# First-pass operand split computed straight from xs and d_col, with the scaled_x staging buffer halved and the root computation moved ahead of the last transposed unit

A Trainium2 kernel in raw Bass, reviewed for correctness before it was run.

## The reference

~~~python
import numpy as np
import jax
import jax.numpy as jnp
def _softmax(x, axis=-1):
    return jax.nn.softmax(x, axis=axis)
def _gelu(x):
    return jax.nn.gelu(x, approximate=True)
def _silu(x):
    return jax.nn.silu(x)
def _sigmoid(x):
    return jax.nn.sigmoid(x)
def _layernorm(x, axis=-1, eps=1e-05):
    m = jnp.mean(x, axis=axis, keepdims=True)
    v = jnp.var(x, axis=axis, keepdims=True)
    return (x - m) / jnp.sqrt(v + eps)
def _scatter_add(tgt, idx, src, axis=0):
    return tgt.at[idx].add(src)
def _segment_sum(src, seg, n):
    return jax.ops.segment_sum(src, seg, n)
kernel_name = 'mk_adj_resnorm_d2_adj_r2_9cea06'
def setup_inputs(seed: int=0):
    np.random.seed(seed)
    _w = jnp.asarray
    def _rec_inputs():
        import jax
        import jax.numpy as jnp
        _gk = jax.random.key(seed)
        x = -9.806e-05 + 1 * jax.random.normal(jax.random.fold_in(_gk, 1), (4096, 128), jnp.float32)
        _w = (1.0 + jnp.arange(4096, dtype=jnp.float32)) ** (-0.5)
        _w = _w / _w.mean()
        _pij = jnp.clip(0.000976562 * _w[:, None] * _w[None, :], 0.0, 1.0)
        _a = jax.random.uniform(jax.random.fold_in(_gk, 2), (4096, 4096)) < _pij
        _a = jnp.logical_or(_a, jnp.eye(4096, dtype=bool))
        _af = _a.astype(jnp.float32)
        _af = _af * jax.random.uniform(jax.random.fold_in(_gk, 3), (4096, 4096), jnp.float32, 0.05, 1)
        adj = _af
        return (x, adj)
    x, adj = _rec_inputs()
    def _L0_gnn_setup():
        import jax, jax.numpy as jnp
        import numpy as np
        def _lap_mul(A, x):
            d = 1.0 / jnp.sqrt(jnp.sum(A, axis=-1))
            return d[:, None] * (A @ (d[:, None] * x))
        key = jax.random.key(seed)
        k1, k2, k3, k4, k5, k6 = jax.random.split(key, 6)
        N, D_IN, D_OUT = (2048, 128, 128)
        x = jax.random.normal(k1, (N, D_IN), dtype=jnp.float32)
        A = jax.random.uniform(k2, (N, N), dtype=jnp.float32)
        s1 = 1.0 / np.sqrt(D_IN)
        W1 = jax.random.uniform(k3, (D_IN, D_OUT), minval=-s1, maxval=s1, dtype=jnp.float32)
        b1 = jax.random.uniform(k4, (D_OUT,), minval=-s1, maxval=s1, dtype=jnp.float32)
        W2 = jax.random.uniform(k5, (D_IN, D_OUT), minval=-s1, maxval=s1, dtype=jnp.float32)
        b2 = jax.random.uniform(k6, (D_OUT,), minval=-s1, maxval=s1, dtype=jnp.float32)
        return {'x': x, 'A': A, 'W1': W1, 'b1': b1, 'W2': W2, 'b2': b2, 'sigma': 1, 'k': 4}
    _L0_gnn_all = _L0_gnn_setup()
    _L0_gnn_in = {k: v for k, v in _L0_gnn_all.items() if k in ('W1', 'b1', 'W2', 'b2')}
    del _L0_gnn_all
    def _L1_gnn_setup():
        import jax, jax.numpy as jnp
        import numpy as np
        N = 4096
        D = 128
        key = jax.random.key(seed)
        kx, ka, kw1, kw2 = jax.random.split(key, 4)
        x = jax.random.normal(kx, (N, D), dtype=jnp.float32)
        A = jax.random.uniform(ka, (N, N), dtype=jnp.float32)
        s = 0.05
        W1 = jax.random.normal(kw1, (D, D), dtype=jnp.float32) * s
        b1 = jnp.zeros((D,), dtype=jnp.float32)
        W2 = jax.random.normal(kw2, (D, D), dtype=jnp.float32) * s
        b2 = jnp.zeros((D,), dtype=jnp.float32)
        return {'x': x, 'A': A, 'W1': W1, 'b1': b1, 'W2': W2, 'b2': b2}
    _L1_gnn_all = _L1_gnn_setup()
    _L1_gnn_in = {k: v for k, v in _L1_gnn_all.items() if k in ('W1', 'b1', 'W2', 'b2')}
    del _L1_gnn_all
    return {'x': x, 'adj': adj, 'L0_gnn_W1': _L0_gnn_in['W1'], 'L0_gnn_b1': _L0_gnn_in['b1'], 'L0_gnn_W2': _L0_gnn_in['W2'], 'L0_gnn_b2': _L0_gnn_in['b2'], 'L1_gnn_W1': _L1_gnn_in['W1'], 'L1_gnn_b1': _L1_gnn_in['b1'], 'L1_gnn_W2': _L1_gnn_in['W2'], 'L1_gnn_b2': _L1_gnn_in['b2']}
def reference(x, adj, L0_gnn_W1, L0_gnn_b1, L0_gnn_W2, L0_gnn_b2, L1_gnn_W1, L1_gnn_b1, L1_gnn_W2, L1_gnn_b2):
    import jax
    import jax.numpy as jnp
    def _L0_gnn_ref(x, A, W1, b1, W2, b2, sigma, k):
        import jax, jax.numpy as jnp
        import numpy as np
        def _lap_mul(A, x):
            d = 1.0 / jnp.sqrt(jnp.sum(A, axis=-1))
            return d[:, None] * (A @ (d[:, None] * x))
        z = _lap_mul(A, x) @ W1 + b1
        z = jax.nn.leaky_relu(z, negative_slope=0.1)
        sq = jnp.sum(z * z, axis=-1)
        d2 = sq[:, None] + sq[None, :] - 2.0 * (z @ z.T)
        d2 = jnp.maximum(d2, 0.0)
        S = jnp.sqrt(d2 + 1e-10)
        S = jnp.exp(-S / (2.0 * sigma))
        order = jnp.argsort(-S, axis=-1)
        ranks = jnp.argsort(order, axis=-1)
        S = jnp.where(ranks < k, S, 0.0)
        A2 = S + A
        out = _lap_mul(A2, x) @ W2 + b2
        return out
    def _L1_gnn_ref(x, A, W1, b1, W2, b2):
        import jax, jax.numpy as jnp
        import numpy as np
        N = 4096
        D = 128
        h = jax.nn.relu(jnp.matmul(A, jnp.matmul(x, W1)) + b1)
        h = jax.nn.relu(jnp.matmul(A, jnp.matmul(h, W2)) + b2)
        return h
    x = _layernorm(x + _L0_gnn_ref(x, adj, L0_gnn_W1, L0_gnn_b1, L0_gnn_W2, L0_gnn_b2, 1, 4), axis=-1)
    x = _layernorm(x + _L1_gnn_ref(x, adj, L1_gnn_W1, L1_gnn_b1, L1_gnn_W2, L1_gnn_b2), axis=-1)
    return x
_drawn_inputs = setup_inputs
def setup_inputs(seed=0):
    import zlib
    import numpy as np
    out = dict(_drawn_inputs(seed))
    spreads = {'L1_gnn_b1': (0.0, 0.1), 'L1_gnn_b2': (0.0, 0.1)}
    factors = {}
    for name, (base, spread) in spreads.items():
        noise = np.random.default_rng([zlib.crc32(name.encode()), seed]).standard_normal(out[name].shape)
        drawn = base * np.exp(spread * noise) if base else spread * noise
        out[name] = jnp.asarray(drawn.astype(out[name].dtype))
    for name, factor in factors.items():
        out[name] = (out[name] * factor).astype(out[name].dtype)
    return out
~~~

## The kernel before

This version passed the check below.

~~~python
from contextlib import ExitStack
import concourse.bass as bass
from concourse import mybir
F32 = mybir.dt.float32
F32R = mybir.dt.float32r
BF16 = mybir.dt.bfloat16
U32 = mybir.dt.uint32
ALU = mybir.AluOpType
ACT = mybir.ActivationFunctionType
AX_X = mybir.AxisListType.X
P = 128
N = 4096
D = 128
NB = N // P
CW = 512
NC = N // CW
RB = CW // P
NU = 4
UB = NB // NU
UW = UB * CW
SB = 2
SUBS = NB // SB
SW = SB * CW
RING = 4
SPU = UB // SB
HB = 4
HW = HB * CW
QB = NB // 4
QW = QB * P
AHEAD = RING
NK = 4
TOP = 8
PASSES = 4
EPS_NORM = 1e-5
EPS_DIST = 1e-10
SLOPE = 0.1
def chunks(eng, body, stages, first_stages, first_prev):
    body(0, 0, first_stages, first_prev)
    with eng.Fori(0, NC // 2 - 1) as k:
        body(2 * k + 1, 1, stages, 2 * k)
        body(2 * k + 2, 0, stages, 2 * k + 1)
    body(NC - 1, 1, stages, NC - 2)
def run_stage(stages, s, prev, par):
    if stages and s in stages:
        for stage in stages[s]:
            stage(prev, par)
def build(nc, x, adj, w1, b1, w2, b2, w3, b3, w4, b4, out):
    ctx = ExitStack()
    with ctx:
        def sb(name, shape, dt=F32):
            return ctx.enter_context(nc.sbuf_tensor(name, shape, dt))
        def sem(name):
            return ctx.enter_context(nc.semaphore(name))
        adjT = nc.dram_tensor("adjT", [NC, P, NB * CW], F32, kind="Internal").ap()
        scaled_rows = nc.dram_tensor("scaled_rows", [N, D], F32, kind="Internal").ap()
        stream = sb("stream", [P, NU, UW])
        high = sb("high", [P, RING, SW], F32R)
        low = sb("low", [P, RING, SW], F32R)
        op_hi = [sb(f"op_hi{i}", [P, N], F32R) for i in range(2)]
        op_lo = [sb(f"op_lo{i}", [P, N], F32R) for i in range(2)]
        xs = sb("xs", [P, NB, D])
        work = sb("work", [P, 2, HW])
        tmp_a = sb("tmp_a", [P, CW])
        tmp_b = sb("tmp_b", [P, CW])
        tmp_c = sb("tmp_c", [P, CW])
        w_sb = sb("w_sb", [P, 4, D])
        b_col = sb("b_col", [P, 3])
        b2_all = sb("b2_all", [P, D])
        ident = sb("ident", [P, P])
        ones = sb("ones", [P, P])
        neg_half = sb("neg_half", [P, P])
        half = sb("half", [P, 1])
        minus_one = sb("minus_one", [P, 1])
        pick = sb("pick", [96, P], BF16)
        part = sb("part", [P, NU, NB])
        row_sum = sb("row_sum", [P, NB])
        root = sb("root", [P, NB])
        d_col = sb("d_col", [P, NB])
        sq_col = sb("sq_col", [P, NB])
        top_val = sb("top_val", [P, 2, TOP])
        top_idx = sb("top_idx", [P, 2, TOP], U32)
        near_val = sb("near_val", [P, NB, NK])
        near_idx = sb("near_idx", [P, NB, NK], U32)
        idx_now = sb("idx_now", [P, 2, NK], U32)
        s_sum = sb("s_sum", [P, NB])
        stats = sb("stats", [P, RB, 6])
        moments = sb("moments", [P, RB, 2])
        std = sb("std", [P, RB])
        rstd = sb("rstd", [P, RB])
        eps_norm = sb("eps_norm", [P, 1])
        eps_dist = sb("eps_dist", [P, 1])
        ps = ctx.enter_context(nc.psum_tensor("ps", [P, 8, CW], F32))
        rows = stream[:, 2:4, :]
        sq_row = work[0:96, 0, :].bitcast(BF16)
        scaled_x = work[:, 1, :].rearrange("p (s n) -> p s n", s=2)
        gath = work[:, 0, 0:2 * NK * D].rearrange("p (s k d) -> p s k d", s=2, k=NK)
        weighed = work[:, 0, 1024:1024 + NK * D].rearrange("p (k d) -> p k d", k=NK)
        paired = work[:, 0, 1536:1536 + 2 * D].rearrange("p (k d) -> p k d", k=2)
        t_rows = work[:, 1, 0:2 * RB * D].rearrange("p (s r d) -> p s r d", s=2, r=RB)
        op_hi_f = [t[:, :].bitcast(F32) for t in op_hi]
        op_lo_f = [t[:, :].bitcast(F32) for t in op_lo]
        high_f = high[:, :, :].bitcast(F32)
        consts_set = sem("consts_set")
        ident_zero = sem("ident_zero")
        passed = sem("passed")
        inputs_in = sem("inputs_in")
        unit_in = [sem(f"unit_in{q}") for q in range(NU)]
        turned = sem("turned")
        turned_out = sem("turned_out")
        turned_stored = [sem(f"turned_stored{i}") for i in range(2)]
        unit_summed = sem("unit_summed")
        sums_step = sem("sums_step")
        root_done = sem("root_done")
        scaled = sem("scaled")
        scaled_hi = sem("scaled_hi")
        scaled_lo = sem("scaled_lo")
        z_hi = sem("z_hi")
        z_lo = sem("z_lo")
        high_made = sem("high_made")
        low_made = sem("low_made")
        sub_used = sem("sub_used")
        t_joined = sem("t_joined")
        acc_taken = sem("acc_taken")
        diag_made = sem("diag_made")
        drow_ready = sem("drow_ready")
        drow_out = sem("drow_out")
        lin_ready = sem("lin_ready")
        lin_out = sem("lin_out")
        z_made = sem("z_made")
        squares_made = sem("squares_made")
        sq_ready = sem("sq_ready")
        sq_first = sem("sq_first")
        sq_rest = sem("sq_rest")
        sq_second = sem("sq_second")
        sq_stored = sem("sq_stored")
        gram_l_made = sem("gram_l_made")
        gram_ready = sem("gram_ready")
        gram_out = sem("gram_out")
        row_first = sem("row_first")
        row_second = sem("row_second")
        top_found = sem("top_found")
        idx_found = sem("idx_found")
        near_kept = sem("near_kept")
        near_step = sem("near_step")
        s_made = sem("s_made")
        scaled_stored = sem("scaled_stored")
        biased = sem("biased")
        idx_copied = sem("idx_copied")
        gathered = [sem(f"gathered{i}") for i in range(2)]
        pool_step = sem("pool_step")
        t_made = sem("t_made")
        out_lin = sem("out_lin")
        norm_step = sem("norm_step")
        var_ready = sem("var_ready")
        std_ready = sem("std_ready")
        x1_made = sem("x1_made")
        x1_kept = sem("x1_kept")
        x1_turned = sem("x1_turned")
        x1_turned_out = sem("x1_turned_out")
        feat_ready = sem("feat_ready")
        feat_hi = sem("feat_hi")
        feat_lo = sem("feat_lo")
        v_ready = sem("v_ready")
        v_hi = sem("v_hi")
        v_lo = sem("v_lo")
        h_turned = sem("h_turned")
        y_made = sem("y_made")
        y_stored = sem("y_stored")
        FREE = 2
        NORM = 3
        LOADS = 9
        block = ctx.enter_context(nc.Block())
        def bank(par):
            return ps[:, par, :]
        def fixed(eng):
            eng.sem_inc(passed, 1)
        def quarter(b, n=RB):
            return slice(b * n, b * n + n)
        @block.sync
        def _(sp):
            sp.dma_start(xs[:, :, :], x.rearrange("(b p) d -> p b d", p=P)).then_inc(inputs_in, 16)
            for i, w in enumerate((w1, w2, w3, w4)):
                sp.dma_start(w_sb[:, i, :], w).then_inc(inputs_in, 16)
            for i, b in enumerate((b1, b3, b4)):
                sp.dma_start(b_col[:, i:i + 1], b.rearrange("(p a) -> p a", a=1)).then_inc(inputs_in, 16)
            sp.dma_start(b2_all[:, :], b2.partition_broadcast(P)).then_inc(inputs_in, 16)
            def load_rows(c, q):
                src = adj[bass.ds(c * CW, CW), q * UB * P:(q + 1) * UB * P].rearrange("(r p) j -> p r j", p=P)
                sp.dma_start(stream[:, q, :].rearrange("p (r j) -> p r j", r=RB), src).then_inc(unit_in[q], 16)
            for q in range(NU):
                load_rows(0, q)
            with sp.Fori(1, NC) as c:
                for q in range(NU):
                    sp.wait_ge(turned, 8 * c + 2 * q - 6)
                    fixed(sp)
                    sp.wait_ge(unit_summed, 4 * c + q - 3)
                    fixed(sp)
                    load_rows(c, q)
            def load_turned(c, q):
                sp.dma_start(stream[:, q, :], adjT[c, :, q * UW:(q + 1) * UW]).then_inc(unit_in[q], 16)
            for i in range(2):
                sp.wait_ge(turned_stored[i], 16 * NU)
            for k in range(PASSES):
                for q in range(NU):
                    if k == 0:
                        sp.wait_ge(turned, 8 * NC - 6 + 2 * q)
                        sp.wait_ge(unit_summed, 4 * NC - 3 + q)
                    else:
                        sp.wait_ge(high_made, SUBS * NC * k + SPU * (q - 3))
                        sp.wait_ge(low_made, SUBS * NC * k + SPU * (q - 3))
                    if k == 1 and q == 2:
                        sp.wait_ge(idx_found, NB + FREE)
                    load_turned(0, q)
                if k == 0:
                    for i in range(2):
                        sp.wait_ge(turned_stored[i], 16 * NC * NU)
                with sp.Fori(1, NC) as c:
                    for q in range(NU):
                        sp.wait_ge(high_made, SUBS * c + (SUBS * NC * k + SPU * (q - 3)))
                        fixed(sp)
                        sp.wait_ge(low_made, SUBS * c + (SUBS * NC * k + SPU * (q - 3)))
                        fixed(sp)
                        load_turned(c, q)
        @block.tensor
        def _(pe):
            mm = nc.tensor.matmul
            pe.wait_ge(consts_set, 2)
            with pe.Fori(0, NC) as c:
                for q in range(NU):
                    pe.wait_ge(unit_in[q], 16 * c + 16)
                    for h in range(2):
                        pe.wait_ge(turned_out, 8 * c + (2 * q + h + 1))
                        for m in range(HB):
                            for r in range(RB):
                                at = r * UB * P + (h * HB + m) * P
                                last = nc.tensor.transpose(ps[:, HB * h + m, r * P:(r + 1) * P],
                                                           stream[:, q, at:at + P], ident[:, :])
                        last.then_inc(turned, 1)
            pe.wait_ge(turned_out, 8 * NC + FREE)
            def a_pass(k, op, operand_ready, stages, first_stages=None, before_end=None):
                def body(c, par, before, prev):
                    pe.wait_ge(acc_taken, c + (NC * k + 1))
                    for s in range(SUBS):
                        run_stage(before, s, prev, 1 - par)
                        if isinstance(c, int) and c == 0:
                            operand_ready(s)
                        n = SUBS * NC * k + s + 1
                        pe.wait_ge(high_made, SUBS * c + n)
                        for m in range(SB):
                            jb = s * SB + m
                            cols = slice(jb * P, (jb + 1) * P)
                            a_hi = high[:, s % RING, m * CW:(m + 1) * CW]
                            mm(bank(par), op_hi[op][:, cols], a_hi, start=jb == 0, stop=False)
                            mm(bank(par), op_lo[op][:, cols], a_hi, start=False, stop=False)
                        pe.wait_ge(low_made, SUBS * c + n)
                        for m in range(SB):
                            jb = s * SB + m
                            last = mm(bank(par), op_hi[op][:, jb * P:(jb + 1) * P],
                                      low[:, s % RING, m * CW:(m + 1) * CW], start=False,
                                      stop=jb == NB - 1 and before_end is None)
                        last.then_inc(sub_used, 1)
                    if before_end is not None:
                        before_end(c, par)
                chunks(pe, body, stages, first_stages, NC - 1)
            def finish(stages):
                for s in sorted(stages):
                    run_stage(stages, s, NC - 1, 1)
            def by_quarter(sem, first):
                def wait(s):
                    if s % (SUBS // 4) == 0:
                        pe.wait_ge(sem, first + s // (SUBS // 4) + 1)
                return wait
            def by_chunk(sem):
                def wait(s):
                    if s % (RB // SB) == 0:
                        pe.wait_ge(sem, s // (RB // SB) + 1)
                return wait
            def spread_d(b, par):
                pe.wait_ge(diag_made, b + 1)
                mm(ps[:, 2, :], ones[:, :], tmp_a[:, :], start=True, stop=True).then_inc(drow_ready, 1)
            def linear1(b, par):
                pe.wait_ge(acc_taken, b + (1 + FREE))
                mm(ps[:, 3, :], w_sb[:, 0, :], tmp_a[:, :], start=True, stop=True).then_inc(lin_ready, 1)
            def norms(b, par):
                pe.wait_ge(squares_made, b + 1)
                mm(ps[:, 4, :], neg_half[:, :], tmp_a[:, :], start=True, stop=True)
                for r in range(RB):
                    last = mm(ps[:, 5, r:r + 1], tmp_a[:, r * P:(r + 1) * P], half[:, :], start=True, stop=True)
                last.then_inc(sq_ready, 1)
            stages0 = {0: [spread_d], 4: [linear1], 9: [norms]}
            a_pass(0, 0, by_quarter(scaled_lo, 0), stages0)
            finish(stages0)
            pe.wait_ge(z_lo, NC)
            pe.wait_ge(sq_stored, NC)
            with pe.Fori(0, NB // 2) as k:
                for par in range(2):
                    pe.wait_ge(gram_l_made, 2 * k + (par + 1))
                    g_hi, g_lo = high[:, par, 0:P], high[:, par, P:2 * P]
                    for j in range(NC):
                        if j % (NC // 2) == 0:
                            pe.wait_ge(gram_out, 4 * k + (2 * par + j // (NC // 2) + 1))
                        cols = slice(j * CW, (j + 1) * CW)
                        mm(ps[:, j, :], g_hi, op_hi[1][:, cols], start=True, stop=False)
                        mm(ps[:, j, :], g_lo, op_hi[1][:, cols], start=False, stop=False)
                        mm(ps[:, j, :], g_hi, op_lo[1][:, cols], start=False, stop=False)
                        last = mm(ps[:, j, :], pick[:, :], sq_row[:, cols], start=False, stop=True)
                        if j % (NC // 2) == NC // 2 - 1:
                            last.then_inc(gram_ready, 1)
            pe.wait_ge(gram_out, 2 * NB + FREE)
            def add_neighbours(c, par):
                pe.wait_ge(t_made, 4 * c + 4)
                for r in range(RB):
                    last = mm(ps[:, par, r * P:(r + 1) * P], t_rows[:, par, r, :], ident[:, :],
                              start=False, stop=r == RB - 1)
                last.then_inc(t_joined, 1)
            def linear2(b, par):
                pe.wait_ge(acc_taken, b + (NC + 1 + FREE))
                for r in range(RB):
                    last = mm(ps[:, 2, r * P:(r + 1) * P], tmp_a[:, r * P:(r + 1) * P], w_sb[:, 1, :],
                              start=True, stop=True)
                last.then_inc(out_lin, 1)
            def turn_x1(b, par):
                pe.wait_ge(x1_made, b + 1)
                for r in range(RB):
                    last = nc.tensor.transpose(ps[:, 3, r * P:(r + 1) * P], tmp_b[:, r * P:(r + 1) * P], ident[:, :])
                last.then_inc(x1_turned, 1)
            def linear3(b, par):
                pe.wait_ge(x1_turned_out, b + 1)
                for r in range(RB):
                    last = mm(ps[:, 4, r * P:(r + 1) * P], tmp_c[:, r * P:(r + 1) * P], w_sb[:, 2, :],
                              start=True, stop=True)
                last.then_inc(feat_ready, 1)
            stages1 = {2: [linear2], 9: [turn_x1], 11: [linear3]}
            a_pass(1, 0, by_quarter(scaled_lo, 4), stages1, None, add_neighbours)
            def linear4(b, par):
                pe.wait_ge(acc_taken, b + (2 * NC + 1 + FREE))
                for r in range(RB):
                    last = mm(ps[:, 2, r * P:(r + 1) * P], tmp_a[:, r * P:(r + 1) * P], w_sb[:, 3, :],
                              start=True, stop=True)
                last.then_inc(v_ready, 1)
            stages2 = {2: [linear4]}
            a_pass(2, 1, by_chunk(feat_lo), stages2, stages1)
            def turn_h(b, par):
                pe.wait_ge(acc_taken, b + (3 * NC + 1 + FREE))
                for r in range(RB):
                    last = nc.tensor.transpose(ps[:, 3, r * P:(r + 1) * P], tmp_a[:, r * P:(r + 1) * P], ident[:, :])
                last.then_inc(h_turned, 1)
            stages3 = {2: [turn_h]}
            a_pass(3, 0, by_chunk(v_lo), stages3, stages2)
            finish(stages3)
        @block.scalar
        def _(act):
            act_fn = nc.scalar.activation
            for freed in (turned_out, gram_out, acc_taken):
                act.sem_inc(freed, FREE)
            def turn_unit(c, q):
                for h in range(2):
                    if not (isinstance(c, int) and c == 0 and q == 0):
                        act.wait_ge(turned_stored[h], 64 * c + 16 * q)
                    act.wait_ge(turned, 8 * c + (2 * q + h + 1))
                    act_fn(work[:, h, :].rearrange("p (m i) -> p m i", m=HB),
                           ps[:, h * HB:(h + 1) * HB, :], ACT.Copy).then_inc(turned_out, 1)
                    act.wait_ge(turned_out, 8 * c + (2 * q + h + 1 + FREE))
                    act.dma_start(adjT[c, :, q * UW + h * HW:q * UW + (h + 1) * HW], work[:, h, :]
                                  ).then_inc(turned_stored[h], 16)
            for q in range(NU):
                turn_unit(0, q)
            with act.Fori(1, NC) as c:
                for q in range(NU):
                    turn_unit(c, q)
            act.wait_ge(sums_step, 1)
            act_fn(root[:, :], row_sum[:, :], ACT.Sqrt).then_inc(root_done, 1)
            def a_pass(k, stages, first_stages, first_prev):
                def body(c, par, before, prev):
                    for s in range(SUBS + 1):
                        run_stage(before, s, prev, 1 - par)
                        if s == SUBS:
                            break
                        if s % SPU == 0:
                            act.wait_ge(unit_in[s // SPU], 16 * c + 16 * (NC * (k + 1) + 1))
                        if not (k == 0 and isinstance(c, int) and c == 0 and s < RING):
                            act.wait_ge(sub_used, SUBS * c + (SUBS * NC * k + s + 1 - RING))
                        act_fn(high[:, s % RING, :], stream[:, s // SPU, (s % SPU) * SW:(s % SPU + 1) * SW],
                               ACT.Copy).then_inc(high_made, 1)
                chunks(act, body, stages, first_stages, first_prev)
            def finish(stages):
                for s in sorted(stages):
                    run_stage(stages, s, NC - 1, 1)
            def scaled_high(n, q):
                act.wait_ge(scaled, q + (4 * n + 1))
                fixed(act)
                src = scaled_x[:, q % 2, :] if isinstance(q, int) else scaled_x[:, 1, :]
                act_fn(op_hi[0][:, bass.ds(q * QW, QW)], src, ACT.Copy).then_inc(scaled_hi, 1)
            def keep_drow(b, par):
                act.wait_ge(drow_ready, b + 1)
                act_fn(tmp_b[:, :], ps[:, 2, :], ACT.Copy).then_inc(drow_out, 1)
            def add_b1(b, par):
                act.wait_ge(lin_ready, b + 1)
                act_fn(tmp_b[:, :], ps[:, 3, :], ACT.Identity, bias=b_col[:, 0:1]).then_inc(lin_out, 1)
            def squares(b, par):
                act.wait_ge(z_made, b + 1)
                fixed(act)
                act_fn(tmp_a[:, :], tmp_c[:, :], ACT.Square).then_inc(squares_made, 1)
                act_fn(op_hi[1][:, bass.ds(b * CW, CW)], tmp_c[:, :], ACT.Copy).then_inc(z_hi, 1)
            def first_row(b, par):
                act.wait_ge(sq_ready, b + 1)
                fixed(act)
                act_fn(sq_row[:, bass.ds(b * CW, CW)], ps[0:96, 4, :], ACT.Copy).then_inc(sq_first, 1)
            def second_row(b, par):
                act.wait_ge(sq_rest, b + 1)
                fixed(act)
                act_fn(sq_row[32:64, bass.ds(b * CW, CW)], tmp_b[32:64, :], ACT.Copy)
                act_fn(sq_row[64:96, bass.ds(b * CW, CW)], tmp_b[64:96, :], ACT.Copy).then_inc(sq_second, 1)
            stages0 = {5: [keep_drow], 9: [add_b1], 11: [squares], 14: [first_row], 16: [second_row]}
            act.wait_ge(turned_stored[1], 16 * NC * NU)
            first = {s: [lambda b, par, q=q: scaled_high(0, q)] for q, s in enumerate((4, 5, 8, 11))}
            a_pass(0, stages0, first, None)
            finish(stages0)
            def gram_row(g, i):
                par = i % 2
                act.wait_ge(idx_found, QB * g + (i + 1))
                for h in range(2):
                    act.wait_ge(gram_ready, 2 * QB * g + (2 * i + h + 1))
                    fixed(act)
                    act_fn(rows[:, par, h * HW:(h + 1) * HW].rearrange("p (m i) -> p m i", m=HB),
                           ps[:, h * HB:(h + 1) * HB, :], ACT.Relu, bias=sq_col[:, bass.ds(QB * g + i, 1)],
                           scale=-1.0).then_inc(gram_out, 1)
                act.wait_ge(gram_out, 2 * QB * g + (2 * i + 2 + FREE))
                act_fn(rows[:, par, HW:2 * HW], rows[:, par, HW:2 * HW], ACT.Copy, scale=-1.0).then_inc(row_second, 1)
            def quarter_s(g):
                vals = near_val[:, bass.ds(g * QB, QB), :]
                act.wait_ge(near_kept, QB * g + (QB + FREE))
                fixed(act)
                act_fn(vals, vals, ACT.Sqrt, bias=eps_dist[:, :], scale=-2.0).then_inc(s_made, 1)
                act.wait_ge(s_made, 3 * g + 1)
                fixed(act)
                act_fn(vals, vals, ACT.Exp, scale=-0.5).then_inc(s_made, 1)
            def quarter_root(g):
                act.wait_ge(near_step, 3 * g + 2)
                fixed(act)
                act_fn(root[:, bass.ds(g * QB, QB)], row_sum[:, bass.ds(g * QB, QB)], ACT.Sqrt).then_inc(s_made, 1)
            def quarter_high(g):
                act.wait_ge(scaled, g + 5)
                fixed(act)
                act.dma_start(scaled_rows[bass.ds(g * QW, QW), :].rearrange("(b p) d -> p b d", p=P),
                              scaled_x[:, 1, :].rearrange("p (b d) -> p b d", d=D)).then_inc(scaled_stored, 16)
                scaled_high(1, g)
            for i in range(QB):
                gram_row(0, i)
            with act.Fori(0, 3) as g:
                for i in range(QB):
                    gram_row(g + 1, i)
                    if i in (1, 3, 5):
                        {1: quarter_s, 3: quarter_root, 5: quarter_high}[i](g)
            def take_acc1(b, par):
                act.wait_ge(t_joined, b + 1)
                act_fn(tmp_a[:, :], bank(par), ACT.Copy).then_inc(acc_taken, 1)
            def deviation(pass3):
                def stage(b, par):
                    act.wait_ge(var_ready, b + (NC * pass3 + 1))
                    act_fn(std[:, :], moments[:, :, 1], ACT.Sqrt, bias=eps_norm[:, :]).then_inc(std_ready, 1)
                return stage
            def keep_x1(b, par):
                act.wait_ge(x1_made, b + 1)
                fixed(act)
                act_fn(xs[:, bass.ds(b * RB, RB), :], tmp_b[:, :].rearrange("p (r d) -> p r d", r=RB),
                       ACT.Copy).then_inc(x1_kept, 1)
            def keep_x1_turned(b, par):
                act.wait_ge(x1_turned, b + 1)
                act_fn(tmp_c[:, :], ps[:, 3, :], ACT.Copy).then_inc(x1_turned_out, 1)
            def feat_high(b, par):
                act.wait_ge(feat_ready, b + 1)
                fixed(act)
                act_fn(op_hi[1][:, bass.ds(b * CW, CW)], ps[:, 4, :], ACT.Copy).then_inc(feat_hi, 1)
            stages1 = {4: [take_acc1], 10: [deviation(0)], 12: [keep_x1], 13: [keep_x1_turned], 15: [feat_high]}
            last_quarter = {4: [lambda b, par: quarter_s(3), lambda b, par: quarter_root(3),
                                lambda b, par: quarter_high(3)]}
            a_pass(1, stages1, last_quarter, None)
            def hidden(k, col):
                def stage(b, par):
                    act.wait_ge(sub_used, SUBS * b + SUBS * (NC * k + 1))
                    act_fn(tmp_a[:, :], bank(par), ACT.Relu, bias=b_col[:, col:col + 1]).then_inc(acc_taken, 1)
                return stage
            def v_high(b, par):
                act.wait_ge(v_ready, b + 1)
                fixed(act)
                act_fn(op_hi[0][:, bass.ds(b * CW, CW)], ps[:, 2, :], ACT.Copy).then_inc(v_hi, 1)
            stages2 = {4: [hidden(2, 1)], 7: [v_high]}
            a_pass(2, stages2, stages1, NC - 1)
            def store_y(b, par):
                act.wait_ge(y_made, b + 1)
                act.dma_start(out[bass.ds(b * CW, CW), :].rearrange("(r p) d -> p r d", p=P),
                              tmp_c[:, :].rearrange("p (r d) -> p r d", r=RB)).then_inc(y_stored, 16)
            stages3 = {4: [hidden(3, 2)], 10: [deviation(1)], 13: [store_y]}
            a_pass(3, stages3, stages2, NC - 1)
            finish(stages3)
            act.wait_ge(y_stored, 16 * NC)
        @block.vector
        def _(dve):
            v = nc.vector
            v.memset(half[:, :], 0.5)
            v.memset(minus_one[:, :], -1.0)
            v.memset(eps_norm[:, :], EPS_NORM)
            v.memset(eps_dist[:, :], EPS_DIST)
            v.memset(neg_half[:, :], -0.5)
            v.memset(ones[:, :], 1.0).then_inc(consts_set, 1)
            for freed in (idx_found, near_kept):
                dve.sem_inc(freed, FREE)
            with dve.Fori(0, NC) as c:
                for q in range(NU):
                    dve.wait_ge(unit_in[q], 16 * c + 16)
                    v.tensor_reduce(out=part[:, q, bass.ds(c * RB, RB)],
                                    in_=stream[:, q, :].rearrange("p (r j) -> p r j", r=RB),
                                    axis=AX_X, op=ALU.add).then_inc(unit_summed, 1)
            dve.wait_ge(unit_summed, NC * NU)
            v.tensor_reduce(out=row_sum[:, :], in_=part[:, :, :].rearrange("p q b -> p b q"),
                            axis=AX_X, op=ALU.add).then_inc(sums_step, 1)
            dve.wait_ge(root_done, 1)
            v.reciprocal(d_col[:, :], root[:, :]).then_inc(sums_step, 1)
            dve.wait_ge(sums_step, 2)
            def scale(n, q):
                src = scaled_x[:, q % 2, :] if isinstance(q, int) and not n else scaled_x[:, 1, :]
                v.tensor_tensor(src.rearrange("p (b d) -> p b d", d=D), xs[:, bass.ds(q * QB, QB), :],
                                d_col[:, bass.ds(q * QB, QB)].unsqueeze(2).to_broadcast([P, QB, D]),
                                ALU.mult).then_inc(scaled, 1)
            def scaled_low(n, q):
                src = scaled_x[:, q % 2, :] if isinstance(q, int) and not n else scaled_x[:, 1, :]
                dve.wait_ge(scaled_hi, q + (4 * n + 1))
                v.tensor_tensor(op_lo[0][:, bass.ds(q * QW, QW)], src, op_hi_f[0][:, bass.ds(q * QW, QW)],
                                ALU.subtract).then_inc(scaled_lo, 1)
            def a_pass(k, stages, first_stages, first_prev):
                def body(c, par, before, prev):
                    for s in range(SUBS + 1):
                        run_stage(before, s, prev, 1 - par)
                        if s == SUBS:
                            break
                        dve.wait_ge(high_made, SUBS * c + (SUBS * NC * k + s + 1))
                        v.tensor_tensor(low[:, s % RING, :], stream[:, s // SPU, (s % SPU) * SW:(s % SPU + 1) * SW],
                                        high_f[:, s % RING, :], ALU.subtract).then_inc(low_made, 1)
                chunks(dve, body, stages, first_stages, first_prev)
            def finish(stages):
                for s in sorted(stages):
                    run_stage(stages, s, NC - 1, 1)
            def diagonal(b, par):
                for r in range(RB):
                    last = v.tensor_scalar(tmp_a[:, r * P:(r + 1) * P], ident[:, :], d_col[:, bass.ds(b * RB + r, 1)],
                                           None, ALU.mult)
                last.then_inc(diag_made, 1)
            def take_acc0(b, par):
                dve.wait_ge(drow_out, b + 1)
                dve.wait_ge(sub_used, SUBS * b + SUBS)
                v.tensor_tensor(tmp_a[:, :], bank(par), tmp_b[:, :], ALU.mult).then_inc(acc_taken, 1)
            def leaky(b, par):
                dve.wait_ge(lin_out, b + 1)
                v.scalar_tensor_tensor(out=tmp_c[:, :], in0=tmp_b[:, :], scalar=SLOPE,
                                       in1=tmp_b[:, :], op0=ALU.mult, op1=ALU.max).then_inc(z_made, 1)
            def z_low(b, par):
                cols = bass.ds(b * CW, CW)
                dve.wait_ge(z_hi, b + 1)
                v.tensor_tensor(op_lo[1][:, cols], tmp_c[:, :], op_hi_f[1][:, cols], ALU.subtract).then_inc(z_lo, 1)
            def rest_of_row(b, par):
                dve.wait_ge(sq_first, b + 1)
                v.tensor_tensor(tmp_b[0:96, :], ps[0:96, 4, :], sq_row[:, bass.ds(b * CW, CW)],
                                ALU.subtract).then_inc(sq_rest, 1)
                v.tensor_copy(sq_col[:, bass.ds(b * RB, RB)], ps[:, 5, 0:RB])
            def third_row(b, par):
                dve.wait_ge(sq_second, b + 1)
                v.tensor_tensor(sq_row[64:96, bass.ds(b * CW, CW)], tmp_b[64:96, :],
                                sq_row[64:96, bass.ds(b * CW, CW)], ALU.subtract).then_inc(sq_stored, 1)
            def scale0(q):
                def stage(b, par):
                    if q == 0:
                        dve.wait_ge(inputs_in, 16 * LOADS)
                        dve.wait_ge(ident_zero, 2)
                        for i in range(2):
                            dve.wait_ge(turned_stored[i], 16 * NC * NU)
                    scale(0, q)
                    scaled_low(0, q)
                return stage
            stages0 = {1: [diagonal], 6: [take_acc0], 10: [leaky], 12: [z_low], 15: [rest_of_row], 16: [third_row]}
            a_pass(0, stages0, {s: [scale0(q)] for q, s in enumerate((4, 5, 8, 11))}, None)
            finish(stages0)
            def search(g, i):
                par = i % 2
                dve.wait_ge(near_kept, QB * g + (i + 1))
                fixed(dve)
                dve.wait_ge(row_first, QB * g + (i + 1))
                fixed(dve)
                dve.wait_ge(row_second, QB * g + (i + 1))
                fixed(dve)
                v.max(out=top_val[:, par, :], in_=rows[:, par, :]).then_inc(top_found, 1)
                dve.wait_ge(top_found, QB * g + (i + 1))
                fixed(dve)
                v.max_index(top_idx[:, par, :], top_val[:, par, :], rows[:, par, :]).then_inc(idx_found, 1)
            def quarter_sums(g):
                cols = bass.ds(g * QB, QB)
                dve.wait_ge(s_made, 3 * g + 2)
                v.tensor_reduce(out=s_sum[:, cols], in_=near_val[:, cols, :], axis=AX_X, op=ALU.add).then_inc(near_step, 1)
                dve.wait_ge(near_step, 3 * g + 1)
                v.tensor_tensor(row_sum[:, cols], row_sum[:, cols], s_sum[:, cols], ALU.add).then_inc(near_step, 1)
            def quarter_scale(g):
                cols = bass.ds(g * QB, QB)
                dve.wait_ge(s_made, 3 * g + 3)
                v.reciprocal(d_col[:, cols], root[:, cols]).then_inc(near_step, 1)
                dve.wait_ge(near_step, 3 * g + 3)
                if not (isinstance(g, int) and g == 0):
                    dve.wait_ge(scaled_stored, 16 * g)
                scale(1, g)
            def quarter_low(g):
                scaled_low(1, g)
            def search_quarter(g, before):
                for i in range(QB):
                    search(g, i)
                    if before is not None and i in (1, 3, 5):
                        {1: quarter_sums, 3: quarter_scale, 5: quarter_low}[i](before)
            search_quarter(0, None)
            search_quarter(1, 0)
            with dve.Fori(1, 3) as g:
                search_quarter(g + 1, g)
            def normalise(pass3, source, made):
                def step(b, i):
                    dve.wait_ge(norm_step, NORM * b + (NORM * NC * pass3 + i))
                def first(b, par):
                    source(b)
                    step(b, 1)
                    for r in range(RB):
                        last = v.bn_stats(stats[:, r, :], tmp_b[:, r * D:(r + 1) * D])
                    last.then_inc(norm_step, 1)
                def second(b, par):
                    step(b, 2)
                    fixed(dve)
                    for r in range(RB):
                        last = v.bn_aggr(moments[:, r, :], stats[:, r, :])
                    last.then_inc(var_ready, 1)
                def third(b, par):
                    dve.wait_ge(std_ready, b + (NC * pass3 + 1))
                    v.reciprocal(rstd[:, :], std[:, :]).then_inc(norm_step, 1)
                    step(b, 3)
                    for r in range(RB):
                        dst = (tmp_c if pass3 else tmp_b)[:, r * D:(r + 1) * D]
                        last = v.tensor_scalar(dst, tmp_b[:, r * D:(r + 1) * D], moments[:, r, 0:1],
                                               rstd[:, r:r + 1], ALU.subtract, ALU.mult)
                    last.then_inc(made, 1)
                return {7: [first], 8: [second], 11: [third]}
            def residual1(b):
                dve.wait_ge(biased, 4)
                dve.wait_ge(out_lin, b + 1)
                for r in range(RB):
                    last = v.scalar_tensor_tensor(out=tmp_b[:, r * D:(r + 1) * D], in0=ps[:, 2, r * P:(r + 1) * P],
                                                  scalar=d_col[:, bass.ds(b * RB + r, 1)],
                                                  in1=xs[:, bass.ds(b * RB + r, 1), :].rearrange("p a d -> p (a d)"),
                                                  op0=ALU.mult, op1=ALU.add)
                last.then_inc(norm_step, 1)
            def feat_low(b, par):
                cols = bass.ds(b * CW, CW)
                dve.wait_ge(feat_hi, b + 1)
                v.tensor_tensor(op_lo[1][:, cols], ps[:, 4, :], op_hi_f[1][:, cols], ALU.subtract).then_inc(feat_lo, 1)
            stages1 = normalise(0, residual1, x1_made) | {16: [feat_low]}
            last_quarter = {1: [lambda b, par: quarter_sums(3)], 2: [lambda b, par: quarter_scale(3)],
                            5: [lambda b, par: quarter_low(3)]}
            a_pass(1, stages1, last_quarter, None)
            def v_low(b, par):
                cols = bass.ds(b * CW, CW)
                dve.wait_ge(v_hi, b + 1)
                v.tensor_tensor(op_lo[0][:, cols], ps[:, 2, :], op_hi_f[0][:, cols], ALU.subtract).then_inc(v_lo, 1)
            stages2 = {8: [v_low]}
            a_pass(2, stages2, stages1, NC - 1)
            def residual2(b):
                dve.wait_ge(h_turned, b + 1)
                v.tensor_tensor(tmp_b[:, :].rearrange("p (r d) -> p r d", r=RB),
                                ps[:, 3, :].rearrange("p (r d) -> p r d", r=RB),
                                xs[:, bass.ds(b * RB, RB), :], ALU.add).then_inc(norm_step, 1)
            stages3 = normalise(1, residual2, y_made) | {16: [lambda b, par: dve.wait_ge(y_stored, 16 * b + 16)]}
            a_pass(3, stages3, stages2, NC - 1)
            finish(stages3)
        @block.gpsimd
        def _(pool):
            g = nc.gpsimd
            g.memset(ident[:, :], 0.0).then_inc(ident_zero, 1)
            g.memset(pick[:, :], 0.0)
            pool.wait_ge(ident_zero, 1)
            g.affine_select(out=ident[:, :], in_=ident[:, :], compare_op=ALU.not_equal, fill=1.0, base=0,
                            pattern=[[-1, P]], channel_multiplier=1).then_inc(ident_zero, 1)
            pool.wait_ge(ident_zero, 2)
            g.memset(pick[0:1, :], 1.0)
            g.memset(pick[32:33, :], 1.0)
            g.memset(pick[64:65, :], 1.0).then_inc(consts_set, 1)
            def gram_left(ib, par):
                if not (isinstance(ib, int) and ib < 2):
                    pool.wait_ge(gram_ready, 2 * ib - 2)
                g.tensor_copy(high[:, par, 0:P], op_hi_f[1][:, bass.ds(ib * P, P)])
                g.tensor_copy(high[:, par, P:2 * P], op_lo_f[1][:, bass.ds(ib * P, P)]).then_inc(gram_l_made, 1)
            def negate(ib, par):
                pool.wait_ge(gram_out, 2 * ib + (1 + FREE))
                g.tensor_tensor(rows[:, par, 0:HW], rows[:, par, 0:HW], minus_one[:, :].to_broadcast([P, HW]),
                                ALU.mult).then_inc(row_first, 1)
            def keep_nearest(ib, par):
                pool.wait_ge(idx_found, ib + (1 + FREE))
                g.tensor_copy(near_val[:, bass.ds(ib, 1), :], top_val[:, par:par + 1, 0:NK])
                g.tensor_copy(near_idx[:, bass.ds(ib, 1), :], top_idx[:, par:par + 1, 0:NK]).then_inc(near_kept, 1)
            def gram_block(ib, par, left=True):
                negate(ib, par)
                if left:
                    gram_left(ib + 2, par)
                if not (isinstance(ib, int) and ib == 0):
                    keep_nearest(ib - 1, 1 - par)
            pool.wait_ge(consts_set, 2)
            pool.wait_ge(sub_used, SUBS * NC)
            pool.wait_ge(z_lo, NC)
            for par in range(2):
                gram_left(par, par)
            def add_b2(q):
                pool.wait_ge(scaled, 4 + q + 1)
                g.tensor_tensor(xs[:, q * QB:(q + 1) * QB, :], xs[:, q * QB:(q + 1) * QB, :],
                                b2_all[:, :].unsqueeze(1).to_broadcast([P, QB, D]), ALU.add).then_inc(biased, 1)
            for q in range(4):
                if q == 0:
                    gram_block(0, 0)
                    gram_block(1, 1)
                with pool.Fori(QB // 2 * q + (q == 0), QB // 2 * (q + 1) - (q == 3)) as k:
                    for par in range(2):
                        gram_block(2 * k + par, par)
                if q:
                    add_b2(q - 1)
            for par in range(2):
                gram_block(NB - 2 + par, par, False)
            keep_nearest(NB - 1, 1)
            pool.wait_ge(scaled_stored, 16 * 4)
            pool.wait_ge(scaled_lo, 8)
            def gather(ib, s):
                g.tensor_copy(idx_now[:, s:s + 1, :], near_idx[:, bass.ds(ib, 1), :]).then_inc(idx_copied, 1)
                pool.wait_ge(idx_copied, ib + 1)
                fixed(pool)
                for n in range(NK):
                    g.indirect_dma_start(out=gath[:, s, n, :], out_offset=None, in_=scaled_rows,
                                         in_offset=bass.IndirectOffsetOnAxis(ap=idx_now[:, s, n:n + 1], axis=0)
                                         ).then_inc(gathered[s], 16)
            def combine(c, r, par):
                s = r % 2
                pool.wait_ge(gathered[s], 16 * NK * 2 * c + 16 * NK * (r // 2 + 1))
                g.tensor_tensor(weighed, gath[:, s, :, :],
                                near_val[:, bass.ds(c * RB + r, 1), :].rearrange("p a k -> p (a k)").unsqueeze(2)
                                .to_broadcast([P, NK, D]), ALU.mult).then_inc(pool_step, 1)
                pool.wait_ge(pool_step, 2 * RB * c + (2 * r + 1))
                g.tensor_tensor(paired, weighed[:, 0:2, :], weighed[:, 2:4, :], ALU.add).then_inc(pool_step, 1)
                pool.wait_ge(pool_step, 2 * RB * c + (2 * r + 2))
                g.tensor_tensor(t_rows[:, par, r, :], paired[:, 0, :], paired[:, 1, :], ALU.add).then_inc(t_made, 1)
            gather(0, 0)
            add_b2(3)
            def body(c, par, before, prev):
                for r in range(RB):
                    if not (isinstance(c, int) and c == NC - 1 and r == RB - 1):
                        gather(c * RB + (r + 1), (r + 1) % 2)
                    combine(c, r, par)
                if not (isinstance(c, int) and c == 0):
                    pool.wait_ge(t_joined, c)
            chunks(pool, body, None, None, None)
_INS = ["x", "adj", "L0_gnn_W1", "L0_gnn_b1", "L0_gnn_W2", "L0_gnn_b2",
        "L1_gnn_W1", "L1_gnn_b1", "L1_gnn_W2", "L1_gnn_b2"]
def kernel(**inputs):
    import numpy as np
    from concourse import bacc, mybir as mb
    from concourse.bass_utils import run_bass_kernel_spmd
    nc = bacc.Bacc("TRN2", target_bir_lowering=False, num_devices=1)
    arrays, args = {}, []
    for name in _INS:
        a = np.ascontiguousarray(inputs[name])
        arrays[f"in_{name}"] = a
        args.append(nc.dram_tensor(f"in_{name}", a.shape, mb.dt.from_np(a.dtype), kind="ExternalInput").ap())
    args.append(nc.dram_tensor("out_x", (N, D), F32, kind="ExternalOutput").ap())
    build(nc, *args)
    r = run_bass_kernel_spmd(nc, [arrays], core_ids=[0])
    return r.results[0]["out_x"]
~~~

## The change

The change shortens the start of the first adjacency pass. The scaled features no longer go through `work`: ScalarE writes the rounded high part of `d*x` into `op_hi[0]` with a per-partition scale, and VectorE forms the low part in one fused multiply-subtract. Because this no longer touches `work`, it need not wait for the last transposed stores, and the degree root is taken before the last unit is turned. `scaled_x` remains only for the second Laplacian, as one quarter-sized buffer, and the `scaled` counts are rebased to match.

~~~diff
--- before.py
+++ after.py
@@ -91,9 +91,9 @@
         eps_dist = sb("eps_dist", [P, 1])
         ps = ctx.enter_context(nc.psum_tensor("ps", [P, 8, CW], F32))
         rows = stream[:, 2:4, :]
         sq_row = work[0:96, 0, :].bitcast(BF16)
-        scaled_x = work[:, 1, :].rearrange("p (s n) -> p s n", s=2)
+        scaled_x = work[:, 1, 0:QW]
         gath = work[:, 0, 0:2 * NK * D].rearrange("p (s k d) -> p s k d", s=2, k=NK)
         weighed = work[:, 0, 1024:1024 + NK * D].rearrange("p (k d) -> p k d", k=NK)
         paired = work[:, 0, 1536:1536 + 2 * D].rearrange("p (k d) -> p k d", k=2)
         t_rows = work[:, 1, 0:2 * RB * D].rearrange("p (s r d) -> p s r d", s=2, r=RB)
@@ -364,13 +364,16 @@
                     act.dma_start(adjT[c, :, q * UW + h * HW:q * UW + (h + 1) * HW], work[:, h, :]
                                   ).then_inc(turned_stored[h], 16)
             for q in range(NU):
                 turn_unit(0, q)
-            with act.Fori(1, NC) as c:
+            with act.Fori(1, NC - 1) as c:
                 for q in range(NU):
                     turn_unit(c, q)
-            act.wait_ge(sums_step, 1)
-            act_fn(root[:, :], row_sum[:, :], ACT.Sqrt).then_inc(root_done, 1)
+            for q in range(NU):
+                if q == NU - 1:
+                    act.wait_ge(sums_step, 1)
+                    act_fn(root[:, :], row_sum[:, :], ACT.Sqrt).then_inc(root_done, 1)
+                turn_unit(NC - 1, q)
             def a_pass(k, stages, first_stages, first_prev):
                 def body(c, par, before, prev):
                     for s in range(SUBS + 1):
                         run_stage(before, s, prev, 1 - par)
@@ -385,13 +388,12 @@
                 chunks(act, body, stages, first_stages, first_prev)
             def finish(stages):
                 for s in sorted(stages):
                     run_stage(stages, s, NC - 1, 1)
-            def scaled_high(n, q):
-                act.wait_ge(scaled, q + (4 * n + 1))
-                fixed(act)
-                src = scaled_x[:, q % 2, :] if isinstance(q, int) else scaled_x[:, 1, :]
-                act_fn(op_hi[0][:, bass.ds(q * QW, QW)], src, ACT.Copy).then_inc(scaled_hi, 1)
+            def dx_high(q):
+                for jb in range(q * QB, (q + 1) * QB):
+                    last = act_fn(op_hi[0][:, jb * P:(jb + 1) * P], xs[:, jb, :], ACT.Copy, scale=d_col[:, jb:jb + 1])
+                last.then_inc(scaled_hi, 1)
             def keep_drow(b, par):
                 act.wait_ge(drow_ready, b + 1)
                 act_fn(tmp_b[:, :], ps[:, 2, :], ACT.Copy).then_inc(drow_out, 1)
             def add_b1(b, par):
@@ -402,8 +404,9 @@
                 fixed(act)
                 act_fn(tmp_a[:, :], tmp_c[:, :], ACT.Square).then_inc(squares_made, 1)
                 act_fn(op_hi[1][:, bass.ds(b * CW, CW)], tmp_c[:, :], ACT.Copy).then_inc(z_hi, 1)
             def first_row(b, par):
+                act.wait_ge(turned_stored[0], 16 * NC * NU)
                 act.wait_ge(sq_ready, b + 1)
                 fixed(act)
                 act_fn(sq_row[:, bass.ds(b * CW, CW)], ps[0:96, 4, :], ACT.Copy).then_inc(sq_first, 1)
             def second_row(b, par):
@@ -411,11 +414,13 @@
                 fixed(act)
                 act_fn(sq_row[32:64, bass.ds(b * CW, CW)], tmp_b[32:64, :], ACT.Copy)
                 act_fn(sq_row[64:96, bass.ds(b * CW, CW)], tmp_b[64:96, :], ACT.Copy).then_inc(sq_second, 1)
             stages0 = {5: [keep_drow], 9: [add_b1], 11: [squares], 14: [first_row], 16: [second_row]}
-            act.wait_ge(turned_stored[1], 16 * NC * NU)
-            first = {s: [lambda b, par, q=q: scaled_high(0, q)] for q, s in enumerate((4, 5, 8, 11))}
-            a_pass(0, stages0, first, None)
+            act.wait_ge(inputs_in, 16 * LOADS)
+            act.wait_ge(sums_step, 2)
+            for q in range(4):
+                dx_high(q)
+            a_pass(0, stages0, None, None)
             finish(stages0)
             def gram_row(g, i):
                 par = i % 2
                 act.wait_ge(idx_found, QB * g + (i + 1))
@@ -439,13 +444,13 @@
                 act.wait_ge(near_step, 3 * g + 2)
                 fixed(act)
                 act_fn(root[:, bass.ds(g * QB, QB)], row_sum[:, bass.ds(g * QB, QB)], ACT.Sqrt).then_inc(s_made, 1)
             def quarter_high(g):
-                act.wait_ge(scaled, g + 5)
+                act.wait_ge(scaled, g + 1)
                 fixed(act)
                 act.dma_start(scaled_rows[bass.ds(g * QW, QW), :].rearrange("(b p) d -> p b d", p=P),
-                              scaled_x[:, 1, :].rearrange("p (b d) -> p b d", d=D)).then_inc(scaled_stored, 16)
-                scaled_high(1, g)
+                              scaled_x.rearrange("p (b d) -> p b d", d=D)).then_inc(scaled_stored, 16)
+                act_fn(op_hi[0][:, bass.ds(g * QW, QW)], scaled_x, ACT.Copy).then_inc(scaled_hi, 1)
             for i in range(QB):
                 gram_row(0, i)
             with act.Fori(0, 3) as g:
                 for i in range(QB):
@@ -517,18 +522,16 @@
                             axis=AX_X, op=ALU.add).then_inc(sums_step, 1)
             dve.wait_ge(root_done, 1)
             v.reciprocal(d_col[:, :], root[:, :]).then_inc(sums_step, 1)
             dve.wait_ge(sums_step, 2)
-            def scale(n, q):
-                src = scaled_x[:, q % 2, :] if isinstance(q, int) and not n else scaled_x[:, 1, :]
-                v.tensor_tensor(src.rearrange("p (b d) -> p b d", d=D), xs[:, bass.ds(q * QB, QB), :],
-                                d_col[:, bass.ds(q * QB, QB)].unsqueeze(2).to_broadcast([P, QB, D]),
-                                ALU.mult).then_inc(scaled, 1)
-            def scaled_low(n, q):
-                src = scaled_x[:, q % 2, :] if isinstance(q, int) and not n else scaled_x[:, 1, :]
-                dve.wait_ge(scaled_hi, q + (4 * n + 1))
-                v.tensor_tensor(op_lo[0][:, bass.ds(q * QW, QW)], src, op_hi_f[0][:, bass.ds(q * QW, QW)],
-                                ALU.subtract).then_inc(scaled_lo, 1)
+            dve.wait_ge(inputs_in, 16 * LOADS)
+            for q in range(4):
+                dve.wait_ge(scaled_hi, q + 1)
+                for jb in range(q * QB, (q + 1) * QB):
+                    cols = slice(jb * P, (jb + 1) * P)
+                    last = v.scalar_tensor_tensor(out=op_lo[0][:, cols], in0=xs[:, jb, :], scalar=d_col[:, jb:jb + 1],
+                                                  in1=op_hi_f[0][:, cols], op0=ALU.mult, op1=ALU.subtract)
+                last.then_inc(scaled_lo, 1)
             def a_pass(k, stages, first_stages, first_prev):
                 def body(c, par, before, prev):
                     for s in range(SUBS + 1):
                         run_stage(before, s, prev, 1 - par)
@@ -566,20 +569,11 @@
             def third_row(b, par):
                 dve.wait_ge(sq_second, b + 1)
                 v.tensor_tensor(sq_row[64:96, bass.ds(b * CW, CW)], tmp_b[64:96, :],
                                 sq_row[64:96, bass.ds(b * CW, CW)], ALU.subtract).then_inc(sq_stored, 1)
-            def scale0(q):
-                def stage(b, par):
-                    if q == 0:
-                        dve.wait_ge(inputs_in, 16 * LOADS)
-                        dve.wait_ge(ident_zero, 2)
-                        for i in range(2):
-                            dve.wait_ge(turned_stored[i], 16 * NC * NU)
-                    scale(0, q)
-                    scaled_low(0, q)
-                return stage
             stages0 = {1: [diagonal], 6: [take_acc0], 10: [leaky], 12: [z_low], 15: [rest_of_row], 16: [third_row]}
-            a_pass(0, stages0, {s: [scale0(q)] for q, s in enumerate((4, 5, 8, 11))}, None)
+            dve.wait_ge(ident_zero, 2)
+            a_pass(0, stages0, None, None)
             finish(stages0)
             def search(g, i):
                 par = i % 2
                 dve.wait_ge(near_kept, QB * g + (i + 1))
@@ -604,11 +598,14 @@
                 v.reciprocal(d_col[:, cols], root[:, cols]).then_inc(near_step, 1)
                 dve.wait_ge(near_step, 3 * g + 3)
                 if not (isinstance(g, int) and g == 0):
                     dve.wait_ge(scaled_stored, 16 * g)
-                scale(1, g)
+                v.tensor_tensor(scaled_x.rearrange("p (b d) -> p b d", d=D), xs[:, cols, :],
+                                d_col[:, cols].unsqueeze(2).to_broadcast([P, QB, D]), ALU.mult).then_inc(scaled, 1)
             def quarter_low(g):
-                scaled_low(1, g)
+                cols = bass.ds(g * QW, QW)
+                dve.wait_ge(scaled_hi, g + 5)
+                v.tensor_tensor(op_lo[0][:, cols], scaled_x, op_hi_f[0][:, cols], ALU.subtract).then_inc(scaled_lo, 1)
             def search_quarter(g, before):
                 for i in range(QB):
                     search(g, i)
                     if before is not None and i in (1, 3, 5):
@@ -709,9 +706,9 @@
             pool.wait_ge(z_lo, NC)
             for par in range(2):
                 gram_left(par, par)
             def add_b2(q):
-                pool.wait_ge(scaled, 4 + q + 1)
+                pool.wait_ge(scaled, q + 1)
                 g.tensor_tensor(xs[:, q * QB:(q + 1) * QB, :], xs[:, q * QB:(q + 1) * QB, :],
                                 b2_all[:, :].unsqueeze(1).to_broadcast([P, QB, D]), ALU.add).then_inc(biased, 1)
             for q in range(4):
                 if q == 0:
~~~

## The check

The check is the build for the chip, then a run in the instruction-level simulator with its race detector on. The run must end, and the outputs must be finite and agree with the reference within bounds. The ways it can end:

A. it passes
B. a data race: two accesses to the same memory (SBUF, PSUM or DRAM) that nothing orders, a PSUM bank conflict among them
C. a semaphore race: a wait that different increments can meet, or an increment or clear that is not ordered with a wait and can change what the wait sees
D. deadlock or hang: instructions wait on each other for ever, whether the build finds the cycle, the simulator stops, or the run times out
E. NaN or inf turns up in an output or on the way
F. wrong values: finite, but they differ from the reference by more than the check allows
G. a read of memory that was never written or still holds another tile's data, or an access out of bounds
H. the build refuses the kernel: no space, an operand or instruction that the hardware rules do not allow, or a check of the builder such as low-precision accumulation
I. the chip stops the program with an error

## The review, before the run

**Peeled last chunk, deadlock.** ACT now waits `sums_step` 1 before `turn_unit(NC - 1, 3)`.
- That needs `unit_summed` 32, so unit (7,3) must be loaded.
- SP's load of (7,3) waits `turned` ≥ 8·7+6−6 = 56 and `unit_summed` ≥ 28. Both concern earlier units, not ACT's last copy.
- PE's transposes of (7,3) need `turned_out` 63 and 64. After (7,2) the count is 62 + FREE = 64, so PE is not blocked either.
- `Fori(1, NC - 1)` covers chunks 1 to 6 and chunk 7 is unrolled. `turned_out` ends at 66, which is what PE waits for.

**Start of pass 0.** DVE waits `root_done`, then raises `sums_step` to 2. ACT waits `inputs_in` 144 (nine loads) and `sums_step` 2, then runs `dx_high`. DVE waits `scaled_hi` q+1. PE waits `scaled_lo` s//4+1. There is no cycle, and SP's chunk 0 loads of `adjT` do not depend on any of these.

**Counts.**
- `scaled`: now four increments in all, from `quarter_scale`. The waits are g+1 in `quarter_high` and q+1 in `add_b2`.
- `scaled_hi`: 4 + 4, with waits q+1 and g+5.
- `scaled_lo`: 4 + 4, with waits 1..4, then 5..8, and Pool's 8.
- No reader of the old `4 + ...` values of `scaled` is left.

**scaled_x against t_rows.** The new `work[:, 1, 0:QW]` is columns 0..1023, exactly the range of `t_rows`. The old second-phase half was 1024..2047, so this overlap is new. Pool first writes `t_rows` after `pool.wait_ge(scaled_stored, 16 * 4)` and `pool.wait_ge(scaled_lo, 8)`. The first closes all four DMA reads. The second closes DVE's reads and, through `scaled_hi`, ACT's. Safe.

**scaled_x reuse between quarters.** Before rewriting it, DVE has waited `scaled_hi` g+4 in the previous `quarter_low` and `scaled_stored` 16·g. The ACT copy in `quarter_high` lost its own second wait, but it follows `act.wait_ge(scaled, g + 1)` and `fixed(act)` in ACT's program order. Safe.

**scaled_x against the transposed stores.** DVE no longer waits on `turned_stored[1]`. SP waits for both at `16 * NC * NU` before loading chunk 1 of pass 0. Those loads raise `unit_in`, ACT waits on it and raises `high_made`, and DVE waits on that. So `quarter_scale(0)` is ordered after the last store, though only transitively. This place deserves the least trust.

**sq_row in work[:, 0].** `first_row` gains `act.wait_ge(turned_stored[0], 16 * NC * NU)`. The other writers of `sq_row` follow it through `sq_first`.

**Other hazards.**
- `root`: ACT rewrites it after `sums_step` 2, so after the reciprocal read it.
- `d_col`: DVE rewrites it after waiting `scaled_hi` 4, so after `dx_high` read it.
- `xs`: Pool's `add_b2` follows `scaled`, hence the same DVE wait.
- `w_sb`, `b_col`, `b2_all`: DVE's `inputs_in` wait moved earlier and still reaches PE and Pool; ACT has its own.
- `ident`: `dve.wait_ge(ident_zero, 2)` is kept before the pass with `diagonal`.
- `op_hi[0]` for the second phase is still written after `gram_ready`, so after pass 0's matmuls.
- Only the last instruction of each quarter increments, as `second_row` and `diagonal` already do on these in-order engines.

**Operands.** `xs[:, jb, :]`, `op_hi[0][:, cols]` and `op_hi_f[0][:, cols]` are all [128,128], and the scalar is [128,1]. Both DVE inputs start at partition 0. The Trainium skill's page "ScalarE: Activation LUTs" allows scale as a per-partition pointer; Copy with such a scale is new in this kernel, which leaves a small build risk.

**Numerics.** ACT rounds `x*d` to fp32 and then to F32R. DVE forms the same product and subtracts the stored high part. This is the old split, with the same block layout because D = P.

A 0.88, B 0.04, C 0.01, D 0.02, E 0.005, F 0.015, G 0.005, H 0.02, I 0.005

Forecast: A.

## The result

The version passed the check.

## Which parts matter

Each of these was run through the same check:

- the change without its part at lines 521 to 581 (from `def scale(n, q):`) of the kernel before: was refused by the build ("IndexError: too many indices for AP: access pattern is 2-dimensional, but 3 were indexed /   line 539, in body: run_stage(before, s, prev, 1 - par) /   line 46, in run_stage: stage(prev, par)")

## Why

The version built, ran to the end with the race detector on, and matched the reference. The ordering reasons below are traced from the code; no run that reached the simulator left out a wait, so those slips are marked "not run".

**The root before the last unit.** ACT runs `act.wait_ge(sums_step, 1)` after unit (7,2) and before unit (7,3). DVE raises `sums_step` once all 32 units are summed, so (7,3) must be loaded while ACT stands still.
- SP's load of (7,3) asks `turned` ≥ 8·7 + 6 − 6 = 56 and `unit_summed` ≥ 28. Both are met by chunks 0 to 6.
- ACT's copies through (7,2) number 62, and with FREE the count is 64, so PE is not held either.
- Slip, not run: put the wait before unit (6,2). `turned_out` then stands at 52 + 2 = 54. PE stops at (6,3), which asks 55, and `turned` stays below 56. SP's load of (7,3) never starts, DVE never raises `sums_step`, and ACT waits for ever.

**`scaled_x` on the columns of `t_rows`.** QW is 1024, so `scaled_x = work[:, 1, 0:QW]` covers the same columns as `t_rows`. Previously the second phase used columns 1024 to 2047. Pool's existing waits separate the two uses.
- `pool.wait_ge(scaled_stored, 16 * 4)` closes the four stores.
- `pool.wait_ge(scaled_lo, 8)` closes DVE's reads and, because DVE waits on `scaled_hi`, ACT's reads too.
- Dropping either wait would leave Pool's writes unordered with a reader (not run).

**`scaled_x` on a buffer that was being stored.** DVE no longer waits for `turned_stored`, and ACT no longer waits for the last count of `turned_stored[1]` before the pass.
- SP waits for both semaphores at `16 * NC * NU` before it loads chunk 1 of pass 0.
- Those loads raise `unit_in`, ACT waits on that and raises `high_made`, and DVE waits on that. `quarter_scale(0)` comes after that pass has ended.
- The new wait in `first_row` sits on the same chain. Its first trip is in chunk 1, where ACT has already waited `unit_in` ≥ 160. It therefore looks redundant (not run without it).

**Rebased counts.**
- `scaled` now has four increments, met by `g + 1` and `q + 1`.
- `scaled_hi` keeps four early and four late, with waits `q + 1` and `g + 5`.
- `scaled_lo` keeps eight.
- Slip, not run: leave `g + 5` in `quarter_high`. ACT would ask for 5 at the first quarter. DVE would have raised 1, and would stop in `quarter_low(0)` at `scaled_hi` 5, which ACT raises only afterwards.

**Early reads of `xs`, `d_col` and the biases.** ACT waits `inputs_in` 16·9 = 144 and `sums_step` 2 before `dx_high`, and DVE waits `inputs_in` itself. DVE rewrites `d_col` only after it waited `scaled_hi` 4, so after ACT's reads. Both operands of the fused instruction start at partition 0.

**Values.** ACT stores the rounded product, and DVE forms `x*d` again and subtracts what was stored. The result stayed within the bounds. Whether it equals the old split bit for bit was not shown.

**The part left out.** Without the new code at lines 521 to 581, the old `scale0` and its helpers stay while `scaled_x` is two-dimensional. The build refused: "access pattern is 2-dimensional, but 3 were indexed". The trace passes through `stage(prev, par)` in pass 0. So the reshaped buffer does not build with the old DVE helpers as they were written. That run never reached the simulator and says nothing about waits or counts. No timing was shown, so the evidence does not settle whether the start became shorter.

## On a chip

No run on a chip was shown. The Trainium skill's page "ScalarE: Activation LUTs" says a scale may be a per-partition pointer applied before the function. Nothing shown settles how silicon rounds into F32R, so the exact high and low parts on a chip remain open.

## The review in hindsight

The forecast of A was right. The deciding step was counting the peeled chunk. The review put SP's load of (7,3) at `turned` ≥ 56 and `unit_summed` ≥ 28, and showed that neither concerns the copy ACT postponed. It also put PE at 64 after (7,2).

It then caught that the smaller `scaled_x` moved onto the columns of `t_rows`, "so this overlap is new", and closed it with Pool's two existing waits. For the removed `turned_stored` waits it named the chain from SP through `unit_in` and `high_made` to DVE. It called that the place of least trust; DVE keeps no direct wait on `turned_stored`, and the chain holds as traced.

The small build risk it kept, Copy with a per-partition scale, was accepted by the build. One detail went unremarked: the wait added to `first_row` lies on the same chain that the review relied on for DVE, so it appears to add no order. That did not affect the forecast.

## What to carry to other kernels

When a staging buffer is shrunk or moved inside a shared region, recompute its columns and compare them with every other view of that region, because a new overlap may rest on waits written for something else. When a use of a buffer is removed, rebase every wait on its semaphores, and convert every remaining index to the new shape: the run with the DVE part left out was refused for exactly such an index. When a wait is moved ahead of work on the same engine, count whether the awaited result can be reached without that work.
